# A change to a kernel

A Trainium2 kernel in raw Bass. Each change is traced through the code before it is run; then its result is given, and at the end why.

## The inputs

The reference program's inputs, by name, type and shape:

~~~text
x: float32 [4, 1024, 256]
ctx_1024: float32 [4, 77, 256]
mask_BxS2_bk0: bool [4, 77]
L0_attn_Wq: float32 [128, 256]
L0_attn_bq: float32 [128]
L0_attn_Wk: float32 [128, 256]
L0_attn_bk: float32 [128]
L0_attn_Wv: float32 [128, 256]
L0_attn_bv: float32 [128]
L0_attn_Wo: float32 [256, 128]
L0_attn_bo: float32 [256]
L0_xattn_w_q: float32 [256, 256]
L0_xattn_b_q: float32 [256]
L0_xattn_w_kv: float32 [256, 512]
L0_xattn_b_kv: float32 [512]
L0_xattn_w_out: float32 [256, 256]
L0_xattn_b_out: float32 [256]
L0_ffn_ln_g: float32 [256]
L0_ffn_ln_b: float32 [256]
L0_ffn_w1: float32 [1024, 256]
L0_ffn_w2: float32 [256, 1024]
L1_attn_Wq: float32 [256, 256]
L1_attn_bq: float32 [256]
L1_attn_Wk: float32 [256, 256]
L1_attn_bk: float32 [256]
L1_attn_Wv: float32 [256, 256]
L1_attn_bv: float32 [256]
L1_attn_Wo: float32 [256, 256]
L1_attn_bo: float32 [256]
L1_attn_conv_w: float32 [16, 16, 3]
L1_attn_conv_b: float32 [16]
L1_xattn_ln_x_g: float32 [256]
L1_xattn_ln_x_b: float32 [256]
L1_xattn_ln_l_g: float32 [256]
L1_xattn_ln_l_b: float32 [256]
L1_xattn_q_gamma: float32 [64]
L1_xattn_k_gamma: float32 [64]
L1_xattn_W_q: float32 [256, 256]
L1_xattn_W_kv: float32 [256, 512]
L1_xattn_W_out: float32 [256, 256]
L1_xattn_b_out: float32 [256]
L1_ffn_gate_w: float32 [8, 256]
L1_ffn_w_gate: float32 [8, 256, 352]
L1_ffn_w_up: float32 [8, 256, 352]
L1_ffn_w_down: float32 [8, 352, 256]
L1_ffn_sw_gate: float32 [256, 704]
L1_ffn_sw_up: float32 [256, 704]
L1_ffn_sw_down: float32 [704, 256]
~~~

## The kernel

This version passes the check below. Parts that the changes do not touch are left out, as marked.

~~~python
import math
from contextlib import ExitStack
import concourse.bass as bass
from concourse import mybir
F32 = mybir.dt.float32
F32R = mybir.dt.float32r
BF16 = mybir.dt.bfloat16
F16 = mybir.dt.float16
I32 = mybir.dt.int32
U32 = mybir.dt.uint32
ALU = mybir.AluOpType
ACT = mybir.ActivationFunctionType
# ... lines 13 to 203 left out
def stage_causal_attention(core, w):
# ... lines 205 to 227 left out
    with ExitStack() as ctx:
# ... lines 229 to 251 left out
        with nc.Block() as block:
# ... lines 253 to 266 left out
            def _(t):
                with t.Fori(0, B) as b:
# ... lines 269 to 320 left out
                    def project(j):
                        t.wait_ge(mixT_ready.sem, mixT_ready.at(TB * b + j + 1))
                        t.wait_ge(added.sem, added.at(TB * b + j))
                        t.matmul(out_at(j), mixT[j % 2][:], wo[:], start=True, stop=True).then_inc(projected.sem, 1)
                    for j in range(TB + 3):
# ... lines 326 to 331 left out
                        if 0 <= j - 3 < TB:
                            project(j - 3)
# ... lines 334 to 420 left out
def stage_context_attention(core, w):
# ... lines 422 to 425 left out
    U = DC * TB
# ... lines 427 to 461 left out
    with ExitStack() as ctx:
# ... lines 463 to 498 left out
        with nc.Block() as block:
# ... lines 500 to 547 left out
            def _(t):
# ... lines 549 to 595 left out
                def project(tile):
                    t.wait_ge(mixT_ready.sem, mixT_ready.at(tile + 1))
                    t.wait_ge(added.sem, added.at(tile))
                    for ch in range(DC):
                        last = t.matmul(out_bank, mixT[:, ch, :], wo[:, ch, :], start=ch == 0, stop=ch == DC - 1)
                    last.then_inc(projected.sem, 1)
# ... lines 602 to 627 left out
                for u in range(ALL + TAIL):
# ... lines 629 to 636 left out
                    if u >= 8 and u % 2 == 0:
                        filled_before(u)
                        project((u - 8) // 2)
# ... lines 640 to 743 left out
                def add(tile):
                    v.wait_ge(biased.sem, biased.at(4 * (tile // TB) + 4))
                    v.wait_ge(projected.sem, projected.at(tile + 1))
                    v.tensor_tensor(X[:, tile, :], out_bank, X[:, tile, :], ALU.add).then_inc(added.sem, 1)
# ... lines 748 to 1366 left out
                    def add(g):
                        for tile in range(4):
                            bank = (4 + tile) * BANK
                            v.wait_ge(summed.sem, summed.at(4 * g + tile + 1))
                            v.scalar_tensor_tensor(X[:, 4 * g + tile, :], PS[:, bank:bank + D], out2,
                                                   X[:, 4 * g + tile, :], ALU.mult, ALU.add)\
                                .then_inc(residual.sem, 1)
# ... lines 1374 to 1382 left out
def stage_conv_attention(core, w):
# ... lines 1384 to 1390 left out
    U = TB * H
    ALL = U * B
    PAIRS = U // 2
# ... lines 1394 to 1434 left out
    with ExitStack() as ctx:
# ... lines 1436 to 1481 left out
        with nc.Block() as block:
# ... lines 1483 to 1554 left out
            def _(t):
# ... lines 1556 to 1603 left out
                def project(b, k, groups):
                    t.wait_ge(normalized.sem, normalized.at(groups))
                    t.wait_ge(mixT_ready.sem, mixT_ready.at(4 * b + 4))
                    if k:
                        t.wait_ge(added.sem, added.at(4 * b + k))
                    for i in range(2):
                        for ch in range(DC):
                            last = t.matmul(back_bank[:, i * D:(i + 1) * D], turned_mix(b, 2 * k + i)[:, ch, :],
                                            wo[:, ch, :], start=ch == 0, stop=ch == DC - 1)
                    last.then_inc(projected.sem, 1)
# ... lines 1614 to 1647 left out
                for u in range(ALL + TAIL):
# ... lines 1649 to 1671 left out
                    if b and at in OUT_FILL:
                        project(b - 1, OUT_FILL[at], groups)
# ... lines 1674 to 1686 left out
            def _(a):
# ... lines 1688 to 1741 left out
                def values(b, side, part):
                    if part == 0:
                        a.wait_ge(v_ready.sem, v_ready.at(4 * b + 4))
                        if b:
                            a.wait_ge(mixed.sem, mixed.at(PAIRS * b - (0 if side else PAIRS // 2)))
# ... lines 1747 to 1857 left out
                def add(b, k):
                    rows = X[:, TB * b + 2 * k:TB * b + 2 * k + 2, :]
                    v.wait_ge(biased.sem, biased.at(4 * b + 4))
                    v.wait_ge(projected.sem, projected.at(4 * b + k + 1))
                    v.tensor_tensor(rows, back_bank.rearrange("p (i d) -> p i d", i=2), rows, ALU.add)\
                        .then_inc(added.sem, 1)
# ... lines 1864 to 1943 left out
    for i, k in enumerate(turned):
        k.passed(32 * len(range(i, PAIRS * B, 3)))
    mixed.passed(PAIRS * B)
# ... lines 1947 to 1952 left out
def stage_latent_attention(core, w):
# ... lines 1954 to 1956 left out
    U = H * TB
    PAIRS = U // 2
# ... lines 1959 to 1996 left out
    with ExitStack() as ctx:
# ... lines 1998 to 2189 left out
        with nc.Block() as block:
# ... lines 2191 to 2201 left out
            def _(t):
# ... lines 2203 to 2207 left out
                        last = t.transpose(bank(k)[:, q * P:(q + 1) * P], n.xn[:, 4 * half + q, ch * P:(ch + 1) * P],
                                           core.ident[:])
                    last.then_inc(n.turned.sem, 1)
                def multiply_qk(b, j):
                    t.wait_ge(n.xT_ready.sem, n.xT_ready.at(4 * b + 4))
                    if j >= 2:
                        t.wait_ge(raw_ready.sem, raw_ready.at(TB * b + j - 1))
                    for ch in range(DC):
                        last = t.matmul(bank(j % 2), n.xT[:, ch, j * P:(j + 1) * P], wqk[:, ch, :], start=ch == 0,
                                        stop=ch == DC - 1)
                    last.then_inc(qk_summed.sem, 1)
                def multiply_v(b, j):
                    if j < 2:
                        t.wait_ge(raw_ready.sem, raw_ready.at(TB * b + TB))
                    else:
                        t.wait_ge(v_left.sem, v_left.at(TB * b + j - 1))
                    for ch in range(DC):
                        last = t.matmul(bank(j % 2)[:, 0:D], n.xT[:, ch, j * P:(j + 1) * P], wv[:, ch, :],
                                        start=ch == 0, stop=ch == DC - 1)
                    last.then_inc(v_summed.sem, 1)
                def turn_qk(b, j):
                    t.wait_ge(unit_ready.sem, unit_ready.at(TB * b + j + 1))
                    t.wait_ge(probs_ready.sem, probs_ready.at(U * b))
                    if j >= 2:
                        t.wait_ge(qk_ready.sem, qk_ready.at(2 * (TB * b + j) - 2))
                    for part in range(2):
                        for h in range(H):
                            twice = unit[j % 2][:, part * H + h, :, :].rearrange("p a e -> p (a e)")
                            last = t.transpose(turned_qk(j, part)[:, h, :], twice, core.ident[:])
                    last.then_inc(qk_turned.sem, 1)
                def scores(b, u):
                    j, h = split(u)
                    g = U * b + u
                    if u == 0:
                        t.wait_ge(qk_ready.sem, qk_ready.at(2 * TB * (b + 1)))
                        t.wait_ge(v_left.sem, v_left.at(TB * (b + 1)))
                        t.wait_ge(cleared.sem, cleared.at(3))
                    if u >= 2:
                        t.wait_ge(probs_ready.sem, probs_ready.at(g - 1))
                    query = QS[:, h, j * P:(j + 1) * P]
                    for half in range(2):
                        cols = slice(half * HALF, (half + 1) * HALF)
                        t.matmul(scores_at(u)[:, cols], query, KH[:, h, cols], start=True, stop=False)
                        t.matmul(scores_at(u)[:, cols], query, KL[:, h, cols], start=False, stop=True)
                    t.matmul(scores_at(u)[:, S:W], query, ctx_KH[:, b, h, :], start=True, stop=False)
                    t.matmul(scores_at(u)[:, S:W], query, ctx_KL[:, b, h, :], start=False, stop=True)\
                        .then_inc(scored.sem, 1)
                def mix_values(b, p):
                    h, pair = p % H, PAIRS * b + p
                    if p == 0:
                        t.wait_ge(v_low.sem, v_low.at(TB * (b + 1)))
                    t.wait_ge(turned[2 * pair % 4].sem, unit_turned(2 * pair))
                    t.wait_ge(turned[(2 * pair + 1) % 4].sem, unit_turned(2 * pair + 1))
                    if p % 2 == 0:
                        t.wait_ge(mixT_ready.sem, mixT_ready.at(pair))
                    mix_bank = mix_at(pair)
                    def moving(part, k):
                        return probsT[pair % 3][:, part * KB + k, :, :].rearrange("p i q -> p (i q)")
                    for k in range(TB):
                        for part in range(2):
                            t.matmul(mix_bank, V[:, k, h, 0:2 * HD], moving(part, k), start=k + part == 0, stop=False)
                    for part in range(2):
                        t.matmul(mix_bank, ctx_values[:, b, h, 0:2 * HD], moving(part, TB)[0:Z, :], start=False,
                                 stop=False)
                    for k in range(TB):
                        for part in range(2):
                            t.matmul(mix_bank[part * HD:(part + 1) * HD, :], V[:, k, h, 2 * HD:3 * HD],
                                     moving(part, k), start=False, stop=False)
                    for part in range(2):
                        last = t.matmul(mix_bank[part * HD:(part + 1) * HD, :], ctx_values[:, b, h, 2 * HD:3 * HD],
                                        moving(part, TB)[0:Z, :], start=False, stop=True)
                    last.then_inc(mixed.sem, 1)
                def project(b, p):
                    pair = PAIRS * b + p
                    t.wait_ge(mixT_ready.sem, mixT_ready.at(pair + 1))
                    t.wait_ge(added.sem, added.at(2 * pair))
                    for i in range(2):
                        last = t.matmul(out_at(i), mixT[pair % 2][:, i, :], wo[:, p % H, :], start=True, stop=True)
                    last.then_inc(projected.sem, 1)
                def behind(b, u):
# ... lines 2288 to 2295 stand in the diff
                            behind(b - 1, U + s)
                        if s == 0:
                            for k in range(4):
                                turn_norm(b, k)
                        if s < TB:
                            multiply_qk(b, s)
                        elif s < TB + 4:
                            multiply_v(b, 2 * (s - TB))
                            multiply_v(b, 2 * (s - TB) + 1)
                        if 0 <= s - 3 < TB:
                            turn_qk(b, s - 3)
                    for u in range(U):
                        scores(b, u)
                        behind(b, u)
                for s in range(STEPS):
                    behind(B - 1, U + s)
            @block.gpsimd
            def _(g):
                for i in range(3):
                    g.memset(halves[i][:, :, W:WP], 0.0).then_inc(cleared.sem, 1)
                def invert(b, j):
                    g.wait_ge(sizes.sem, sizes.at(TB * b + j + 1))
                    g.tensor_scalar(floor[:, j, :], size[:, j, :], 1.0 / HD, RMS_FLOOR, ALU.mult, ALU.max)\
                        .then_inc(floored.sem, 1)
                    g.wait_ge(floored.sem, floored.at(TB * b + j + 1))
                    g.wait_ge(unit_ready.sem, unit_ready.at(TB * b))
                    g.tensor_tensor(inv[:, j, :], floor[:, j, :], core.minus_half[:, 0:G8], ALU.pow)\
                        .then_inc(inverse.sem, 1)
                def values_low(b, j):
                    g.wait_ge(v_middle.sem, v_middle.at(TB * b + j + 1))
                    g.tensor_tensor(V[:, j, :, 2 * HD:3 * HD], left[j % 2][:], V[:, j, :, HD:2 * HD], ALU.subtract)\
                        .then_inc(v_low.sem, 1)
                def add_bias(tile):
                    g.wait_ge(n.normed.sem, n.normed.at(tile + 1))
                    g.tensor_tensor(X[:, tile, :], X[:, tile, :], bo[:], ALU.add).then_inc(biased.sem, 1)
                def low(i):
                    g.wait_ge(probs_high.sem, probs_high.at(i + 1))
                    g.tensor_tensor(halves[i % 3][:, 1, 0:W], probs[i % 3][:], halves[i % 3][:, 0, 0:W], ALU.subtract)\
                        .then_inc(probs_low.sem, 1)
                def rstd_step(b, step):
                    at = n.pow_steps.at(6 * b + step)
                    var = n.mv[:, :, 1:2].rearrange("p t a -> p (t a)")
                    if step == 0:
                        g.wait_ge(n.normed.sem, n.normed.at(TB * b))
                        g.wait_ge(n.mv_done.sem, n.mv_done.at(TB * b + TB))
                        g.tensor_scalar(n.tmp[:], var, 1e-5, 1.0, ALU.add, ALU.mult).then_inc(n.pow_steps.sem, 1)
                        return
                    g.wait_ge(n.pow_steps.sem, at)
                    if step == 1:
                        g.tensor_tensor(n.tmp2[:], n.tmp[:], core.minus_half[:, 0:TB], ALU.pow)\
                            .then_inc(n.pow_steps.sem, 1)
                    if step == 2:
                        g.tensor_tensor(n.tmp[:], n.tmp2[:], n.tmp2[:], ALU.mult).then_inc(n.pow_steps.sem, 1)
                    if step == 3:
                        g.tensor_tensor(n.tmp3[:], n.tmp[:], var, ALU.mult).then_inc(n.pow_steps.sem, 1)
                    if step == 4:
                        g.tensor_scalar(n.tmp[:], n.tmp3[:], 1e-5, 1.0, ALU.add, ALU.mult)\
                            .then_inc(n.pow_steps.sem, 1)
                    if step == 5:
                        g.tensor_tensor(n.tmp3[:], n.tmp[:], core.minus_half[:, 0:TB], ALU.pow)\
                            .then_inc(n.pow_steps.sem, 1)
                    if step == 6:
                        g.tensor_tensor(n.rstd[:], n.tmp3[:], n.tmp2[:], ALU.mult).then_inc(n.rstd_ready.sem, 1)
                for b in range(B):
                    for s in range(STEPS):
                        if s < TB:
                            invert(b, s)
                            if b == 0:
                                add_bias(s)
                        if TB <= s < TB + 4:
                            values_low(b, 2 * (s - TB))
                            values_low(b, 2 * (s - TB) + 1)
                    for u in range(U):
                        low(U * b + u)
                        if b + 1 < B and 15 <= u < 22:
                            rstd_step(b + 1, u - 15)
                        if b + 1 < B and 23 <= u < 23 + TB:
                            add_bias(TB * (b + 1) + u - 23)
            @block.scalar
            def _(a):
# ... lines 2376 to 2398 left out
                def value_high(b, j):
                    a.wait_ge(v_summed.sem, v_summed.at(TB * b + j + 1))
                    a.wait_ge(mixed.sem, mixed.at(PAIRS * b))
# ... lines 2402 to 2423 left out
                def behind(b, u):
                    if u >= 8 and u % 4 == 0 and (u - 8) // 2 < PAIRS:
                        copy_mix(PAIRS * b + (u - 8) // 2)
                        copy_mix(PAIRS * b + (u - 8) // 2 + 1)
# ... lines 2428 to 2433 left out
                                move_norm(b, k)
                        if s < TB:
                            move_raw(b, s)
                        if TB <= s < TB + 4:
                            value_high(b, 2 * (s - TB))
                            value_high(b, 2 * (s - TB) + 1)
                        if 0 <= s - 3 < TB:
                            qk_copy(b, s - 3)
                        if TB <= s < TB + 4:
                            value_middle(b, 2 * (s - TB))
                            value_middle(b, 2 * (s - TB) + 1)
                    for u in range(U):
                        behind(b, u)
                        exps(U * b + u)
                        high(U * b + u)
                for s in range(STEPS):
                    behind(B - 1, U + s)
            @block.vector
            def _(v):
                def normalize_qk(b, j):
                    v.wait_ge(inverse.sem, inverse.at(TB * b + j + 1))
                    v.wait_ge(qk_turned.sem, qk_turned.at(TB * b + j - 1))
                    v.wait_ge(raw_ready.sem, raw_ready.at(TB * b + j + 1))
                    v.tensor_tensor(unit[j % 2][:], raw[j % 3][:].unsqueeze(2).to_broadcast([P, G8, 2, HD]),
                                    inv[:, j, :].unsqueeze(2).unsqueeze(3).to_broadcast([P, G8, 2, HD]), ALU.mult)\
                        .then_inc(unit_ready.sem, 1)
                def qk_low(b, j):
                    cols = slice(j * P, (j + 1) * P)
                    v.wait_ge(q_high.sem, q_high.at(TB * b + j + 1))
                    v.scalar_tensor_tensor(QS[HD:P, :, cols], turned_qk(j, 0)[HD:P], q_gamma[HD:P, 0:1],
                                           QS[HD:P, :, cols].bitcast(F32), ALU.mult, ALU.subtract)\
                        .then_inc(qk_ready.sem, 1)
                    v.wait_ge(k_high.sem, k_high.at(TB * b + j + 1))
                    v.scalar_tensor_tensor(KL[:, :, cols], turned_qk(j, 1), k_gamma[:, 0:1],
                                           KH[:, :, cols].bitcast(F32), ALU.mult, ALU.subtract)\
                        .then_inc(qk_ready.sem, 1)
                def add_squares(b, j):
                    v.wait_ge(squared.sem, squared.at(TB * b + j + 1))
                    v.tensor_reduce(size[:, j, :], square[:], AXIS.X, ALU.add).then_inc(sizes.sem, 1)
                def value_left(b, j):
                    v.wait_ge(v_high.sem, v_high.at(TB * b + j + 1))
                    v.wait_ge(v_low.sem, v_low.at(TB * b + j - 1))
                    v.tensor_tensor(left[j % 2][:], bank(j % 2)[:, 0:D].rearrange("p (h e) -> p h e", h=H),
                                    V[:, j, :, 0:HD], ALU.subtract).then_inc(v_left.sem, 1)
                def maximum(b, u):
                    g = U * b + u
                    v.wait_ge(scored.sem, scored.at(g + 1))
                    v.tensor_tensor(scores_at(u)[:, S:W], scores_at(u)[:, S:W], lowered[:, b, :], ALU.add)\
                        .then_inc(masked.sem, 1)
                    v.wait_ge(masked.sem, masked.at(g + 1))
                    v.tensor_reduce(own_neg_max[g % 2][:], scores_at(u), AXIS.X, ALU.max, negate=True)\
                        .then_inc(own_max.sem, 1)
                    v.wait_ge(own_max.sem, own_max.at(g + 1))
                    v.wait_ge(probs_ready.sem, probs_ready.at(g - 1))
                    v.tensor_scalar(neg_max[g % 2][:], own_neg_max[g % 2][:], LIFT, None, ALU.add)\
                        .then_inc(max_ready.sem, 1)
                def invert(pair):
                    v.wait_ge(probs_ready.sem, probs_ready.at(2 * pair + 2))
                    v.wait_ge(added.sem, added.at(2 * pair - 6))
                    v.reciprocal(inv_sum[pair % 4][:], sums[pair % 2][:]).then_inc(inverted.sem, 1)
                def add(pair):
                    b, p = pair // PAIRS, pair % PAIRS
                    v.wait_ge(projected.sem, projected.at(pair + 1))
                    v.wait_ge(inverted.sem, inverted.at(pair + 1))
                    v.wait_ge(biased.sem, biased.at(TB * (b + 1)))
                    v.wait_ge(added.sem, added.at(2 * pair))
                    for i in range(2):
                        tile = X[:, TB * b + 2 * (p // H) + i, :]
                        v.scalar_tensor_tensor(tile, out_at(i), inv_sum[pair % 4][:, i:i + 1], tile, ALU.mult,
                                               ALU.add).then_inc(added.sem, 1)
                def stats(b, tile):
                    v.wait_ge(n.mv_done.sem, n.mv_done.at(TB * b))
                    v.bn_stats(n.stats[:, tile, :], X[:, TB * b + tile, :]).then_inc(n.stats_done.sem, 1)
                def aggregate(b, tile):
                    v.wait_ge(n.normed.sem, n.normed.at(TB * b))
                    v.wait_ge(n.stats_done.sem, n.stats_done.at(TB * b + tile + 1))
                    v.bn_aggr(n.mv[:, tile, :], n.stats[:, tile, :]).then_inc(n.mv_done.sem, 1)
                def apply(b, tile):
                    v.wait_ge(n.turned.sem, n.turned.at(4 * b))
                    v.wait_ge(n.rstd_ready.sem, n.rstd_ready.at(b + 1))
                    v.tensor_scalar(n.xn[:, tile, :], X[:, TB * b + tile, :], n.mv[:, tile, 0:1],
                                    n.rstd[:, tile:tile + 1], ALU.subtract, ALU.mult).then_inc(n.normed.sem, 1)
# ... lines 2516 to 2523 stand in the diff
                            behind(b - 1, U + s)
                        if 0 <= s - 2 < TB:
                            normalize_qk(b, s - 2)
                        if TB <= s < TB + 4:
                            value_left(b, 2 * (s - TB))
                            value_left(b, 2 * (s - TB) + 1)
                        if 0 <= s - 3 < TB:
                            qk_low(b, s - 3)
                        if s < TB:
                            add_squares(b, s)
                    for u in range(U):
                        maximum(b, u)
                        behind(b, u)
                        if b + 1 < B and 8 <= u < 12:
                            stats(b + 1, 2 * u - 16)
                            stats(b + 1, 2 * u - 15)
                        if b + 1 < B and 11 <= u < 15:
                            aggregate(b + 1, 2 * u - 22)
                            aggregate(b + 1, 2 * u - 21)
                        if b + 1 < B and 22 <= u < 22 + TB:
                            apply(b + 1, u - 22)
                for s in range(STEPS):
                    behind(B - 1, U + s)
    n.done(B, True)
    cleared.passed(6)
    qk_ready.passed(2 * TILES)
    for k in (qk_summed, raw_ready, squared, sizes, floored, inverse, unit_ready, qk_turned, q_high, k_high, v_summed,
              v_high, v_left, v_middle, v_low, biased):
        k.passed(TILES)
    for k in (scored, masked, own_max, max_ready, probs_ready, probs_high, probs_low, added):
        k.passed(ALL)
    for k in turned:
        k.passed(16 * ALL // 4)
    for k in (mixed, inverted, mixT_ready, projected):
        k.passed(PAIRS * B)
def stage_expert_ffn(core, w, out):
    nc, PS, X = core.nc, core.PS, core.X
    c = core.count
    E, F = 8, 352
    FK = [P, P, F - 2 * P]
    SHARED = E
    ROUTED = 2 * NT + E - 1
    A0, R0, B0 = 0, NT, NT + ROUTED
    K = B0 + NT
    GU = DC * F
    NW = 2 * GU + 3 * D
    SCALE = 2.5
    EARLY = 3
    const_built = c("f_const_built")
    gate_in = c("f_gate_in")
    weight_in = [c(f"f_weight_in{i}") for i in range(E + 2)]
    weight_high = c("f_weight_high")
    weight_low = c("f_weight_low")
    saved = [c(f"f_saved{b}") for b in range(B)]
    stats_done, mv_done = c("f_stats_done"), c("f_mv_done")
    eps_added, rstd_ready = c("f_eps_added"), c("f_rstd_ready")
    normed = c("f_normed")
    turned, xT_ready = c("f_turned"), c("f_xT_ready")
    gated = c("f_gated")
    route = c("f_route_steps")
    route_exp = c("f_route_exp")
    ranked = c("f_ranked")
    spread = c("f_spread", False)
    rows_cleared = c("expert_rows_cleared")
    x_turned, x_high, x_low = c("f_x_turned"), c("f_x_high"), c("f_x_low")
    upped, silu_ready, product = c("f_upped"), c("f_silu"), c("f_product")
    h_turned, h_high, h_low = c("f_h_turned"), c("f_h_high"), c("f_h_low")
    downed = c("f_downed")
    a_added, y_kept, b_added, b_steps = c("f_a_added"), c("f_y_kept"), c("f_b_added"), c("f_b_steps")
    a_in, a_out = [c(f"f_a_in{i}") for i in range(3)], [c(f"f_a_out{i}") for i in range(3)]
    x_in, y_out = [c(f"f_x_in{i}") for i in range(3)], [c(f"f_y_out{i}") for i in range(2)]
    b_in, b_out = [c(f"f_b_in{i}") for i in range(3)], [c(f"f_b_out{i}") for i in range(3)]
    g_in = [c(f"f_g_in{i}", False) for i in range(4)]
    kept = nc.dram_tensor("f_kept_rows", (NT * P, D), F32, kind="Internal").ap()
    xs, ys = core.expert_rows, nc.dram_tensor("f_expert_out", (ROUTED * P, D), F32, kind="Internal").ap()
    result = out.rearrange("b s d -> (b s) d")
    def rows(dram, t):
        return dram[t * P:(t + 1) * P, :]
    with ExitStack() as ctx:
        base = (nc.sbuf_base + 31) // 32 * 32
# ... lines 2604 to 2646 left out
        before_f, before = tmp("before_f", [P, P]), tmp("before", [P, P], BF16)
# ... lines 2648 to 3142 left out
~~~

## The check

Each version is built for the chip and then run in the instruction-level simulator with its race detector on. The run must end, and the outputs must be finite and agree with the reference within bounds. A version can fail by a data race, a semaphore race, a deadlock, NaN or inf, wrong values, a read of memory that it has not written, or a refusal by the build. The simulator fills memory that was never written with NaN and refuses most reads of bytes that still belong to an earlier tile. The race detector takes semaphore waits and drains, with what follows from them, as order. Queue order serves between TensorE's matmuls and transposes, except in the row-tile case below; on another engine it does not order a compute instruction's write after an earlier compute instruction's read, whatever the distance. It also counts as data races, when nothing orders them, two engines on one PSUM bank and 32-partition quadrant, reads included; two matmuls from different row tiles of one tiling mode into one bank and quadrant; and two Pool instructions in which different Q7 cores both read or both write the same 16 partitions, the cores being counted from each operand's start partition. A wait on an engine's compute instruction covers its earlier compute instructions. Most reads of SBUF or PSUM bytes last written under another tensor's name are refused, padding included.

## Change 1, to the kernel above

~~~diff
--- before.py
+++ after.py
@@ -2288,8 +2288,8 @@
                     if u >= 7 and u % 4 == 3 and (u - 7) // 2 < PAIRS:
                         mix_values(b, (u - 7) // 2)
                         mix_values(b, (u - 7) // 2 + 1)
-                    if u >= 8 and u % 2 == 0 and (u - 8) // 2 < PAIRS:
-                        project(b, (u - 8) // 2)
+                    if u >= 9 and u % 2 and (u - 9) // 2 < PAIRS:
+                        project(b, (u - 9) // 2)
                 for b in range(B):
                     for s in range(STEPS):
                         if b:
@@ -2516,8 +2516,8 @@
                 def behind(b, u):
                     if u >= 2 and u % 2 == 0 and (u - 2) // 2 < PAIRS:
                         invert(PAIRS * b + (u - 2) // 2)
-                    if u >= 9 and u % 2 and (u - 9) // 2 < PAIRS:
-                        add(PAIRS * b + (u - 9) // 2)
+                    if u >= 10 and u % 2 == 0 and (u - 10) // 2 < PAIRS:
+                        add(PAIRS * b + (u - 10) // 2)
                 for b in range(B):
                     for s in range(STEPS):
                         if b:
~~~

### Trace

1. Hunk 1 (TensorE `behind`, latent stage): `project(b, p)` moves from even `u` from 8 with p = (u-8)//2 to odd `u` from 9 with p = (u-9)//2. It reads `mixT[pair % 2]` and `wo`, writes `out_at(0)` and `out_at(1)`, waits on `mixT_ready` and `added`, and increments `projected`. Hunk 2 (VectorE `behind`): `add(pair)` moves from odd `u` from 9 to even `u` from 10. It reads `out_at` and `inv_sum[pair % 4]`, updates two tiles of `X`, and increments `added` twice. No shape, allocation or operand changes.

2. Sizes. `stats(b + 1, 2 * u - 16)` and `stats(b + 1, 2 * u - 15)` for u = 8..11 cover tiles 0..7, so TB = 8. U = H * TB and PAIRS = U // 2. Last `project`: p = PAIRS-1 at u = 9 + U - 2 = U+7 (before, U+6). Last `add`: u = 10 + U - 2 = U+8 (before, U+7). Does the tail reach U+8? The tail runs `behind(B - 1, U + s)` for s in range(STEPS), and the loop body handles s up to TB+3 = 11, so STEPS is at least 12 and s = 8 is reached. No pair is dropped.

3. Hunk 1, is `project` still satisfiable? `project(0)` at u = 9 waits `mixT_ready.at(1)` and `added.at(0)`. ScalarE issues `copy_mix` for pairs 0 and 1 at u = 8, after the mixes TensorE issued at u = 7. `project(1)` at u = 11 follows `mix_values` of pairs 2 and 3, which wait `mixT_ready.at(2)`; that is met by the u = 8 copies and does not depend on `project(1)`. `project(1)` also waits `added.at(2)`, which is `add(0)` on VectorE, now at u = 10. So TensorE depends on VectorE passing u = 10. Whether `copy_mix` waits on `projected` lies in lines left out; `copy_mix(3)` stands at u = 12, after `project(1)` at 11, so such a wait would only point backwards.

4. Hunk 2, reads of `out_at`. `add(0)` at u = 10 waits `projected.at(1)`, given by `project(0)` at TensorE u = 9. `project(1)` waits `added.at(2)`, so the bank is not overwritten before both adds have finished. These two waits keep TensorE and VectorE ordered on that bank, independent of where the calls stand.

5. Hunk 2, neighbours in the same `behind`. Parities have changed: `invert` runs at even `u` with `if u >= 2 and u % 2 == 0`, pair = (u-2)//2, and `add` now shares those steps, placed after it. `invert` has `v.wait_ge(added.sem, added.at(2 * pair - 6))`, which guards the four slots of `inv_sum[pair % 4]`. By hand for b = 0:
   - u = 2, 4, 6: pairs 0, 1, 2 wait for counts -6, -4, -2, which ask for nothing.
   - u = 8: pair 3 waits for 0, met.
   - u = 10: pair 4 waits `added.at(2)`, slot 4 % 4 = 0, the slot that `add(0)` reads.

6. Who supplies the 2? `added` is incremented in `add`, once for each i in range(2), so `add(0)` takes the count from 0 to 2. The final `added.passed(ALL)` agrees: 2 per pair over PAIRS * B pairs. Before the change `add(0)` stood at u = 9, ahead of `invert(4)` at u = 10. Now at u = 10 the order is `maximum(0, 10)`, `invert(4)`, `add(0)`.

7. Could `add(0)` overtake the wait? Both are on the VectorE instruction stream, in that block's program order, and the Trainium skill's PSUM page gives VectorE's queue as strict FIFO. The wait of `invert(4)` therefore holds back everything after it, `add(0)` included. Could another engine raise `added`? `added` of this stage is incremented only in VectorE's `add`; TensorE only waits on it in `project`. Is U large enough to reach u = 10? `22 <= u < 22 + TB` inside `range(U)` shows that it is. So the wait is for an instruction behind it on its own queue.

8. Consequence: VectorE stops at u = 10 with `added` at 0. TensorE then stops at `project(1)` at u = 11 at the latest, and ScalarE and GpSimd stop for want of later maxima. No timing changes this.

9. Ranking: the self-wait in step 6 is certain on every schedule and is met at the first batch. The `out_at` accesses are closed by `projected` and `added`, and the tail length is sufficient. No race is shown ahead of it. The forecast is a deadlock at `invert(4)`.

Verdict before the run: it deadlocks (chance of passing: 2 in 100).

### Result

The version deadlocked.

~~~text
DeadlockException: Deadlock detected!
simulate(): machine quiescent with 43 timeline(s) still parked — deadlock:
  core 0 I-34890: parked on SemWait { wait: SyncWait { sync_type: semaphore, id: 137, ant_name: Some("probs_low"), wait_mode: sem_ge_imm, wait_value: Some(76), wait_reg: None }, receive_overhead_ns: 0 }
  core 0 I-35593: parked on SemWait { wait: SyncWait { sync_type: semaphore, id: 146, ant_name: Some("added"), wait_mode: sem_ge_imm, wait_value: Some(66), wait_reg: None }, receive_overhead_ns: 29 }
  core 0 I-39563: parked on SemWait { wait: SyncWait { sync_type: semaphore, id: 136, ant_name: Some("probs_high"), wait_mode: se
~~~

## Trying a fix

Steps 5 to 8 found it: `invert(4)` waits ahead of `add(0)`. The cut message's `added` wait for 66 fits `added.at(2)`, likely over a base of 64; `probs_low` at 76 likely follows. `add` must precede `invert`, which keeps its wait and the moved steps.

~~~diff
--- before.py
+++ after.py
@@ -2515,8 +2515,8 @@
                                     n.rstd[:, tile:tile + 1], ALU.subtract, ALU.mult).then_inc(n.normed.sem, 1)
                 def behind(b, u):
+                    if u >= 10 and u % 2 == 0 and (u - 10) // 2 < PAIRS:
+                        add(PAIRS * b + (u - 10) // 2)
                     if u >= 2 and u % 2 == 0 and (u - 2) // 2 < PAIRS:
                         invert(PAIRS * b + (u - 2) // 2)
-                    if u >= 10 and u % 2 == 0 and (u - 10) // 2 < PAIRS:
-                        add(PAIRS * b + (u - 10) // 2)
                 for b in range(B):
                     for s in range(STEPS):
~~~

At u = 10 `add(0)` needs `project(0)`, issued at u = 9 before `scores(10)`, and `inverted.at(1)` from u = 2, so it completes and supplies the 2 for `invert(4)`. Every later pair repeats this. `inv_sum` stays guarded by the unchanged wait. The remaining risk is a left-out wait in `copy_mix` or `exps`; both likely look back to earlier steps, and the last `add` at U + 8 lies inside the tail. Chance of passing: 93 in 100.

The patched version passed the check.

The run confirms that the deadlock is cured: `added` is raised ahead of the wait that needs it, and every wait stays. The patched version was not run on a chip. Both hunks keep their new steps. No freedom is given up: wherever `invert` and `add` share a step, the kept wait of that `invert` already asks for that `add`. The forecast guessed at left-out lines for `copy_mix`, `exps` and the tail; the pass agrees with it.

## Why change 1 failed

A wait can be met only by an increment that does not stand behind it on its own queue: VectorE's is strict FIFO by the Trainium skill's PSUM page. `invert(p + 4)` needs 2p + 2, which `add(p)` completes; before the change `add(p)` ran one step earlier. A chip would hang too (not run): the debugging page lists an unsatisfiable set of semaphore waits as a cause of hangs.

The trace in hindsight. The forecast was right, and steps 5 to 7 decided it. Step 2's claim that STEPS is at least 12 is inferred, since its definition is left out. Step 6 uses ALL, whose definition in this stage is also left out. Step 7's statement that only VectorE's `add` raises `added` rests partly on left-out lines; the deadlock agrees with it. Step 3 left the waits of `copy_mix` open. The patched version keeps hunk 1 and both new step conditions, so its pass settles that doubt and the tail length for the simulator.

To carry over. When calls change order on an in-order queue, in one loop step or across steps, compare the counts: if a call waits for a count that cannot be reached without an increment that now stands behind it, the queue blocks itself.
